# A change to a kernel

A Trainium2 kernel in Tile for eight cores. Each change is traced through the code before it is run; then its result is given, and at the end why.

## The reference

~~~python
import numpy as np
import jax
import jax.numpy as jnp
def _softmax(x, axis=-1):
    return jax.nn.softmax(x, axis=axis)
def _gelu(x):
    return jax.nn.gelu(x, approximate=True)
def _silu(x):
    return jax.nn.silu(x)
def _sigmoid(x):
    return jax.nn.sigmoid(x)
def _layernorm(x, axis=-1, eps=1e-05):
    m = jnp.mean(x, axis=axis, keepdims=True)
    v = jnp.var(x, axis=axis, keepdims=True)
    return (x - m) / jnp.sqrt(v + eps)
def _scatter_add(tgt, idx, src, axis=0):
    return tgt.at[idx].add(src)
def _segment_sum(src, seg, n):
    return jax.ops.segment_sum(src, seg, n)
kernel_name = 'mk_adaln_d1_jaxref_r4_19d30b'
def setup_float32(seed: int=0):
    np.random.seed(seed)
    _w = jnp.asarray
    def _L0_attn_setup():
        import jax, jax.numpy as jnp
        import numpy as np
        import math
        N_HEAD = 16
        HEAD_QKV = 256
        WM_DECAY_LENGTH = 512
        WM_DECAY_RATE = 1.0
        WM_ECHOIC = 16
        def decay_weight_matrix(n):
            dl = WM_DECAY_LENGTH - WM_ECHOIC + 1
            nums = jnp.linspace(0.0, 1.0, dl)
            decay_values = 1.0 - jnp.power(nums, 1.0 / (np.e * WM_DECAY_RATE))
            decay_values = jnp.concatenate([jnp.ones(WM_ECHOIC - 1), decay_values])
            decay_values = decay_values[:n]
            idx = jnp.arange(n)[:, None] - jnp.arange(n)[None, :]
            mat = decay_values[jnp.clip(idx, 0, n - 1)]
            return jnp.tril(mat).astype(jnp.float32)
        key = jax.random.key(0)
        k1, k2, k3 = jax.random.split(key, 3)
        B, T, C = (2, 512, 256)
        x = jax.random.normal(k1, (B, T, C), dtype=jnp.float32)
        W_attn = jax.random.normal(k2, (C, 3 * HEAD_QKV), dtype=jnp.float32) * (1.0 / math.sqrt(C))
        W_proj = jax.random.normal(k3, (HEAD_QKV, C), dtype=jnp.float32) * (1.0 / math.sqrt(HEAD_QKV))
        return {'x': x, 'W_attn': W_attn, 'W_proj': W_proj}
    _L0_attn_in = _L0_attn_setup()
    def _L0_ffn_setup():
        import jax, jax.numpy as jnp
        import numpy as np
        ALPHA = 1.0
        key = jax.random.key(0)
        ks = jax.random.split(key, 7)
        B, S, IN, OUT = (8, 2048, 256, 256)
        RANK, DDIM, UDIM = (4, 100, 50)
        return {'hidden_states': jax.random.normal(ks[0], (B, S, IN), dtype=jnp.float32), 'W': jax.random.normal(ks[1], (OUT, IN), dtype=jnp.float32) * 0.02, 'b': jax.random.normal(ks[2], (OUT,), dtype=jnp.float32) * 0.02, 'lora_down': jax.random.normal(ks[3], (RANK, DDIM), dtype=jnp.float32) * 0.1, 'lora_up': jax.random.normal(ks[4], (UDIM, RANK), dtype=jnp.float32) * 0.1, 'down_aux': jax.random.normal(ks[5], (DDIM, IN), dtype=jnp.float32) * 0.03, 'up_aux': jax.random.normal(ks[6], (OUT, UDIM), dtype=jnp.float32) * 0.03}
    _L0_ffn_in = _L0_ffn_setup()
    _L0_c = _w((lambda *s: np.random.randn(*s).astype(np.float32) * 0.05)(1, 256))
    _L0_wmod = _w((lambda *s: np.random.randn(*s).astype(np.float32) * 0.05)(256, 6 * 256) * 256 ** (-0.5))
    _d = {'L0_attn_x': _L0_attn_in['x'], 'L0_attn_W_attn': _L0_attn_in['W_attn'], 'L0_attn_W_proj': _L0_attn_in['W_proj'], 'L0_ffn_W': _L0_ffn_in['W'], 'L0_ffn_b': _L0_ffn_in['b'], 'L0_ffn_lora_down': _L0_ffn_in['lora_down'], 'L0_ffn_lora_up': _L0_ffn_in['lora_up'], 'L0_ffn_down_aux': _L0_ffn_in['down_aux'], 'L0_ffn_up_aux': _L0_ffn_in['up_aux'], 'L0_c': _L0_c, 'L0_wmod': _L0_wmod}
    _x0 = _d['L0_attn_x']
    _d['L0_attn_x'] = jax.random.normal(jax.random.fold_in(jax.random.key(0), 1), (1, 4096, 256), dtype=_x0.dtype)
    del _x0
    return _d
def reference_float32(L0_attn_x, L0_attn_W_attn, L0_attn_W_proj, L0_ffn_W, L0_ffn_b, L0_ffn_lora_down, L0_ffn_lora_up, L0_ffn_down_aux, L0_ffn_up_aux, L0_c, L0_wmod):
    def _L0_attn_ref(x, W_attn, W_proj):
        import jax, jax.numpy as jnp
        import numpy as np
        import math
        N_HEAD = 16
        HEAD_QKV = 256
        WM_DECAY_LENGTH = 512
        WM_DECAY_RATE = 1.0
        WM_ECHOIC = 16
        def decay_weight_matrix(n):
            dl = WM_DECAY_LENGTH - WM_ECHOIC + 1
            nums = jnp.linspace(0.0, 1.0, dl)
            decay_values = 1.0 - jnp.power(nums, 1.0 / (np.e * WM_DECAY_RATE))
            decay_values = jnp.concatenate([jnp.ones(WM_ECHOIC - 1), decay_values])
            decay_values = decay_values[:n]
            idx = jnp.arange(n)[:, None] - jnp.arange(n)[None, :]
            mat = decay_values[jnp.clip(idx, 0, n - 1)]
            return jnp.tril(mat).astype(jnp.float32)
        B, T, C = x.shape
        hd = HEAD_QKV // N_HEAD
        qkv = x @ W_attn
        q, k, v = jnp.split(qkv, 3, axis=-1)
        q = q.reshape(B, T, N_HEAD, hd).transpose(0, 2, 1, 3)
        k = k.reshape(B, T, N_HEAD, hd).transpose(0, 2, 1, 3)
        v = v.reshape(B, T, N_HEAD, hd).transpose(0, 2, 1, 3)
        att = jnp.einsum('bhqd,bhkd->bhqk', q, k) * (1.0 / math.sqrt(hd))
        causal = jnp.tril(jnp.ones((T, T), dtype=bool))
        att = jnp.where(causal, att, -jnp.inf)
        att = jax.nn.softmax(att, axis=-1)
        att = att * decay_weight_matrix(T)
        y = jnp.einsum('bhqk,bhkd->bhqd', att, v)
        y = y.transpose(0, 2, 1, 3).reshape(B, T, HEAD_QKV)
        return y @ W_proj
    def _L0_ffn_ref(hidden_states, W, b, lora_down, lora_up, down_aux, up_aux):
        import jax, jax.numpy as jnp
        import numpy as np
        ALPHA = 1.0
        lilora_weight = up_aux @ (lora_up @ (lora_down @ down_aux))
        base = jnp.einsum('bsi,oi->bso', hidden_states, W) + b
        delta = jnp.einsum('bsi,oi->bso', hidden_states, lilora_weight)
        return base + ALPHA * delta
    x = L0_attn_x
    mod = (_silu(L0_c) @ L0_wmod).reshape(L0_c.shape[0], 6, 1, -1)
    sa, ca, ga, sb, cb, gb = (mod[:, 0], mod[:, 1], mod[:, 2], mod[:, 3], mod[:, 4], mod[:, 5])
    ga = (2 * (ga >= 0) - 1) * jnp.maximum(jnp.abs(ga), 0.25)
    gb = (2 * (gb >= 0) - 1) * jnp.maximum(jnp.abs(gb), 0.25)
    h = _layernorm(x, axis=-1) * (1 + ca) + sa
    x = x + ga * _L0_attn_ref(h, L0_attn_W_attn, L0_attn_W_proj)
    h = _layernorm(x, axis=-1) * (1 + cb) + sb
    x = x + gb * _L0_ffn_ref(h, L0_ffn_W, L0_ffn_b, L0_ffn_lora_down, L0_ffn_lora_up, L0_ffn_down_aux, L0_ffn_up_aux)
    return x
_drawn_inputs = setup_float32
def setup_float32(seed=0):
    import zlib
    import numpy as np
    out = dict(_drawn_inputs(seed))
    spreads = {}
    factors = {'L0_attn_W_attn': 4.512,
     'L0_attn_W_proj': 4.462,
     'L0_ffn_b': 200.0,
     'L0_ffn_lora_down': 8.0,
     'L0_ffn_lora_up': 8.0,
     'L0_ffn_down_aux': 8.0,
     'L0_ffn_up_aux': 8.0,
     'L0_ffn_W': 8.0}
    for name, (base, spread) in spreads.items():
        noise = np.random.default_rng([zlib.crc32(name.encode()), seed]).standard_normal(out[name].shape)
        drawn = base * np.exp(spread * noise) if base else spread * noise
        out[name] = jnp.asarray(drawn.astype(out[name].dtype))
    for name, factor in factors.items():
        out[name] = (out[name] * factor).astype(out[name].dtype)
    return out
def setup_inputs():
    return {k: jnp.asarray(v).astype(jnp.bfloat16) for k, v in setup_float32(0).items()}
def reference(**inputs):
    out = reference_float32(**{k: v.astype(jnp.float32) for k, v in inputs.items()})
    return jax.tree.map(lambda v: v.astype(jnp.bfloat16), out)
~~~

## The kernel

This version passes the check below.

~~~python
import math
import numpy as np
import concourse.bass as bass
import concourse.tile as tile
from concourse import mybir
from concourse.kernels.custom_comms.mesh import tile_mesh_allgather_device, tile_mesh_alltoall_device
ENG = mybir.EngineType
F32 = mybir.dt.float32
BF = mybir.dt.bfloat16
I32 = mybir.dt.int32
AF = mybir.ActivationFunctionType
OP = mybir.AluOpType
AX = mybir.AxisListType
GROUPS = [list(range(8))]
T, C, HD = 4096, 256, 16
NB = T // 128
NC = T // 512
SCALE = 0.25
SHIFT_RAW = 48.0 / SCALE
DEN_LIMIT = 1.0e37
def input_shard_spec():
    return {}
def kernel(tc: tile.TileContext, ins: dict, outs: list) -> None:
    nc = tc.nc
    out = outs[0]
    x = ins["L0_attn_x"]
    pid = nc.partition_id()
    import contextlib
    with contextlib.ExitStack() as es:
        const = es.enter_context(tc.tile_pool(name="const", bufs=1))
        big = es.enter_context(tc.tile_pool(name="big", bufs=1))
        work = es.enter_context(tc.tile_pool(name="work", bufs=3))
        ppool = es.enter_context(tc.tile_pool(name="ppool", bufs=8))
        pdpool = es.enter_context(tc.tile_pool(name="pdpool", bufs=6))
        jpool = es.enter_context(tc.tile_pool(name="jpool", bufs=3))
        spool = es.enter_context(tc.tile_pool(name="spsum", bufs=3, space=bass.MemoryType.PSUM))
        apool = es.enter_context(tc.tile_pool(name="apsum", bufs=1, space=bass.MemoryType.PSUM))
        prep = es.enter_context(tc.tile_pool(name="prep", bufs=1, space=bass.MemoryType.PSUM))
        early = [True]
        def prep_tile(shape, dt=F32, big_bank=True):
            if early[0] and big_bank:
                return spool.tile(shape, dt, tag="S", name="prep")
            return prep.tile(shape, dt, tag="prep", name="prep")
        LASTP = 2
        ORDER = [7, 6, 1, 0, 3, 2, 5, 4]
        xl = const.tile([128, 5, C], BF, name="xl")
        nc.sync.dma_start(out=xl[:], in_=x[0].rearrange("(b p) c -> p b c", p=128)[:, NB - 5:NB, :])
        ccol = const.tile([128, 2], BF, name="ccol")
        nc.scalar.dma_start(out=ccol[:], in_=ins["L0_c"][0, :].rearrange("(k p) -> p k", p=128))
        xres = const.tile([128, 4, C], BF, name="xres")
        xrv = x[0].rearrange("(a r j) c -> j r a c", a=4, r=8)
        wmod = const.tile([128, 2, 1536], BF, name="wmod")
        wmv = ins["L0_wmod"].rearrange("(k p) n -> p k n", p=128)
        wl = const.tile([128, 2, 3, 32], BF, name="wl")
        wav = ins["L0_attn_W_attn"].rearrange("(k p) (t r c) -> p k t r c", p=128, t=3, r=8)
        nc.scalar.dma_start(out=wmod[:, :, 0:512], in_=wmv[:, :, 0:512])
        nc.scalar.preload_act_table_set("natural_log_exp_and_others")
        nc.sync.dma_start(out=xres[:, 0:1, :], in_=xrv[:, bass.ds(pid, 1), 0, :])
        for k in range(2):
            nc.sync.dma_start(out=wl[:, k], in_=wav[:, k, :, bass.ds(pid, 1), :].rearrange("p t r c -> p t (r c)"))
        nc.sync.dma_start(out=xres[:, 1:4, :], in_=xrv[:, bass.ds(pid, 1), 1:4, :].rearrange("j r a c -> j (r a) c"))
        nc.sync.dma_start(out=wmod[:, :, 512:1536], in_=wmv[:, :, 512:1536])
        wp = const.tile([32, 8, C], BF, name="wp")
        nc.sync.dma_start(out=wp[:], in_=ins["L0_attn_W_proj"].rearrange("(r p) c -> p r c", p=32))
        wf = const.tile([128, 2, C], BF, name="wf")
        nc.sync.dma_start(out=wf[:], in_=ins["L0_ffn_W"].rearrange("(k p) c -> p k c", p=128))
        ld = const.tile([4, 100], BF, name="ld")
        nc.sync.dma_start(out=ld[:], in_=ins["L0_ffn_lora_down"][:, :])
        lu = const.tile([50, 4], BF, name="lu")
        nc.sync.dma_start(out=lu[:], in_=ins["L0_ffn_lora_up"][:, :])
        da = const.tile([100, C], BF, name="da")
        nc.sync.dma_start(out=da[:], in_=ins["L0_ffn_down_aux"][:, :])
        ua = const.tile([128, 2, 50], BF, name="ua")
        nc.sync.dma_start(out=ua[:], in_=ins["L0_ffn_up_aux"].rearrange("(k p) c -> p k c", p=128))
        bB = const.tile([128, C], BF, name="bB")
        nc.sync.dma_start(out=bB[:], in_=ins["L0_ffn_b"].rearrange("(o c) -> o c", o=1).broadcast_to((128, C)))
        ident = const.tile([128, 128], BF, name="ident")
        minm = const.tile([128, 128], BF, name="minm")
        mneg = const.tile([128, 128], BF, name="mneg")
        onesh = const.tile([128, 2, 32], BF, name="onesh")
        kbias = const.tile([128, 1], F32, name="kbias")
        krow = const.tile([128, 2], F32, name="krow")
        dt_tile = const.tile([128, 640], BF, name="dt")
        mp = [const.tile([128, 4, 64], BF, name=f"mp{i}") for i in range(2)]
        vp = big.tile([128, NB, 64], BF, name="vp")
        dd = const.tile([128, 640], F32, name="dd")
        eps = const.tile([128, 1], F32, name="eps")
        XF = C + 2
        og = [const.tile([128, XF], BF, name=f"og{i}") for i in range(4)]
        E = [big.tile([128, 8, XF], BF, name=f"E{i}") for i in range(4)]
        wkq = const.tile([128, 2, 128], BF, name="wkq")
        wk, wq = wkq[:, :, 0:64], wkq[:, :, 64:128]
        hl = const.tile([128, 4, 2, 128], BF, name="hl")
        hT = [big.tile([128, 8, 2, 128], BF, name=f"hT{i}") for i in range(4)]
        KT = big.tile([128, T], BF, name="KT")
        dmax = const.tile([128, NC], F32, name="dmax")
        modc = const.tile([128, 4, 2], F32, name="modc")
        QZ = [big.tile([128, T], BF, name=f"QZ{h}") for h in range(2)]
        hL = const.tile([128, 2, 5, 128], BF, name="hL")
        s3 = const.tile([128, 2, 3], BF, name="s3")
        sa_, ca_, sb_, cb_ = 0, 1, 2, 3
        def pool_constants_1():
            nc.gpsimd.memset(ident[:], 1.0)
            nc.gpsimd.affine_select(out=ident[:], in_=ident[:], pattern=[[-1, 128]], compare_op=OP.is_equal,
                                    fill=0.0, base=0, channel_multiplier=1)
            nc.gpsimd.memset(krow[:], 0.0)
            nc.gpsimd.affine_select(out=krow[:], in_=krow[:], pattern=[[-32, 2]], compare_op=OP.not_equal,
                                    fill=1.0, base=-16, channel_multiplier=1)
            nc.gpsimd.iota(dd[:], pattern=[[1, 640]], base=-15, channel_multiplier=-1,
                           allow_small_or_imprecise_dtypes=True)
        def pool_constants_2():
            nc.gpsimd.memset(minm[:], 3.3e38)
            nc.gpsimd.affine_select(out=minm[:], in_=minm[:], pattern=[[1, 128]], compare_op=OP.is_ge,
                                    fill=0.0, base=0, channel_multiplier=-1)
            nc.gpsimd.memset(mneg[:], 0.0)
            nc.gpsimd.affine_select(out=mneg[:], in_=mneg[:], pattern=[[-1, 128]], compare_op=OP.is_ge,
                                    fill=-1.0e30, base=0, channel_multiplier=1)
            nc.gpsimd.memset(onesh[:], 0.0)
            nc.gpsimd.memset(onesh[:, 0, 0:16], 1.0)
            nc.gpsimd.memset(onesh[:, 1, 16:32], 1.0)
        def decay_weights():
            u = const.tile([128, 640], F32, name="du")
            nc.vector.tensor_scalar(u[:], dd[:], 1e-12, 496.0, op0=OP.max, op1=OP.min)
            nc.scalar.activation(u[:], u[:], AF.Ln, scale=1.0 / 496.0)
            yield
            nc.scalar.activation(u[:], u[:], AF.Exp, scale=1.0 / math.e)
            yield
            nc.vector.tensor_scalar(u[:], u[:], -1.0, 1.0, op0=OP.mult, op1=OP.add)
            nc.vector.scalar_tensor_tensor(dt_tile[:], dd[:], 496.0, u[:], op0=OP.is_lt, op1=OP.mult)
            yield
        def silu_parts():
            sg = const.tile([128, 2], F32, name="sg")
            nc.scalar.activation(sg[:], ccol[:], AF.Exp, scale=-1.0)
            nc.scalar.activation(sg[:], sg[:], AF.Ln, bias=1.0)
            nc.scalar.activation(sg[:], sg[:], AF.Exp, scale=-1.0)
            sl = const.tile([128, 2], F32, name="sl")
            nc.gpsimd.tensor_tensor(sl[:], sg[:], ccol[:], op=OP.mult)
            res = const.tile([128, 2], F32, name="res")
            nc.gpsimd.tensor_copy(s3[:, :, 0], sl[:])
            nc.gpsimd.tensor_tensor(res[:], sl[:], s3[:, :, 0], op=OP.subtract)
            nc.gpsimd.tensor_copy(s3[:, :, 1], res[:])
            nc.gpsimd.tensor_tensor(res[:], res[:], s3[:, :, 1], op=OP.subtract)
            nc.gpsimd.tensor_copy(s3[:, :, 2], res[:])
        def mod_columns(vs, slot):
            modp = prep_tile([128, 4, 3], big_bank=False)
            for vi, v in enumerate(vs):
                for cc in range(2):
                    for k in range(2):
                        nc.tensor.matmul(modp[:, 2 * vi + cc, :],
                                         wmod[:, k, 256 * v + 128 * cc:256 * v + 128 * cc + 128],
                                         s3[:, k, :], start=(k == 0), stop=(k == 1))
            yield
            nc.vector.reduce_sum(modc[:, slot:slot + 2, :].rearrange("p a b -> p (a b)"), modp[:], axis=AX.X)
            nc.vector.tensor_scalar(modc[:, slot + 1, :], modc[:, slot + 1, :], 1.0, None, op0=OP.add)
            yield
        def qk_weights():
            for k in range(2):
                for t, w in ((0, wq), (1, wk)):
                    nc.gpsimd.tensor_copy(w[:, k, :].rearrange("p (h d) -> p h d", h=2)[:, :, 0:16],
                                          wl[:, k, t, :].rearrange("p (h d) -> p h d", h=2))
        def rstd_of(var_ap, n):
            v = work.tile([128, n], F32, tag="nv", name="nv")
            nc.scalar.activation(v[:], var_ap, AF.Ln, bias=eps[:])
            nc.scalar.activation(v[:], v[:], AF.Exp, scale=-0.5)
            return v
        def ln_tiles(n, name):
            return (const.tile([128, n, 6], F32, name=name + "s"), const.tile([128, n, 2], F32, name=name + "m"),
                    const.tile([128, n], F32, name=name + "r"))
        def ln_rstd(mv, rs):
            nc.scalar.activation(rs[:], mv[:, :, 1], AF.Ln, bias=eps[:])
            nc.scalar.activation(rs[:], rs[:], AF.Exp, scale=-0.5)
        def ln_norm(src, mv, rs, n, engines, name):
            xn = const.tile([128, n, C], BF, name=name + "n")
            if "s" in engines or "p" in engines:
                nmr = const.tile([128, n], F32, name=name + "b")
                nc.vector.scalar_tensor_tensor(nmr[:], mv[:, :, 0], -1.0, rs[:], op0=OP.mult, op1=OP.mult)
            for a in range(n):
                if engines[a] == "v":
                    nc.vector.tensor_scalar(xn[:, a, :], src[:, a, :], mv[:, a, 0:1], rs[:, a:a + 1],
                                            op0=OP.subtract, op1=OP.mult)
                elif engines[a] == "s":
                    nc.scalar.activation(xn[:, a, :], src[:, a, :], AF.Identity, bias=nmr[:, a:a + 1],
                                         scale=rs[:, a:a + 1])
                else:
                    nc.gpsimd.tensor_scalar(xn[:, a, :], src[:, a, :], rs[:, a:a + 1], nmr[:, a:a + 1],
                                            op0=OP.mult, op1=OP.add)
            return xn
        def ln_mod(dst, xn, n, engines):
            tps = [prep_tile([128, n, 128], BF) for _ in range(2)]
            for k in range(2):
                for a in range(n):
                    nc.tensor.transpose(tps[k][:, a, :], xn[:, a, 128 * k:128 * k + 128], ident[:])
            for k in range(2):
                if engines[k] == "s":
                    nc.scalar.activation(dst[k], tps[k][:], AF.Identity,
                                         bias=modc[:, sa_, k:k + 1], scale=modc[:, ca_, k:k + 1])
                else:
                    nc.vector.tensor_scalar(dst[k], tps[k][:], modc[:, ca_, k:k + 1], modc[:, sa_, k:k + 1],
                                            op0=OP.mult, op1=OP.add)
        def h_gather(p):
            tile_mesh_allgather_device(tc, hT[p][:], hl[:, p], "R p k f -> S p R k f", replica_groups=GROUPS)
        def hslice(c, k):
            if c == NC - 1:
                return hL[:, k, 1:5, :]
            return hT[c // 2][:, 4 * (c % 2):4 * (c % 2) + 4, k, :]
        def four(t, c):
            return t[:, 512 * c:512 * c + 512].rearrange("p (a j) -> p a j", a=4)
        def project(w, c, psum, last=True):
            for k in range(2):
                nc.tensor.matmul(psum[:], w[:, k, :], hslice(c, k), start=(k == 0), stop=(k == 1 and last))
        def kq_stage(c, eng="v"):
            kp = prep_tile([128, 4, 128])
            project(wkq, c, kp)
            yield
            if eng == "s":
                nc.scalar.activation(four(KT, c), kp[:], AF.Identity, bias=kbias[:])
            else:
                nc.vector.tensor_scalar(four(KT, c), kp[:], kbias[:], None, op0=OP.add)
            for h in range(2):
                nc.sync.dma_start(out=QZ[h][32 * h:32 * h + 32, 512 * c:512 * c + 512],
                                  in_=KT[64 + 32 * h:96 + 32 * h, 512 * c:512 * c + 512])
            yield
        def v_stage(p):
            v_ = prep_tile([128, 8, 32])
            for a in range(8):
                for k in range(2):
                    nc.tensor.matmul(v_[:, a, :], hT[p][:, a, k, :], wl[:, k, 2, :], start=(k == 0), stop=(k == 1))
            yield
            nc.vector.tensor_copy(vp[:, 8 * p:8 * p + 8, :].rearrange("p a (h d) -> p a h d", h=4)[:, :, 0:4:3, :],
                                  v_[:].rearrange("p a (h d) -> p a h d", h=2))
            yield
        def put_max(c, mx, h, shift):
            nc.vector.tensor_scalar(mp[c % 2][:, :, 32 * h + 16], mx[:, :, h], -1.0, -shift, op0=OP.mult, op1=OP.add)
        def sample_max(c):
            mx = work.tile([128, 4, 2], F32, tag="mx", name="mx")
            for h in range(2):
                sp = prep_tile([128, 4, 128])
                for a2 in range(4):
                    a = 4 * c + a2
                    kb = max(a - 1, 0)
                    nc.tensor.matmul(sp[:, a2, :], QZ[h][:, 128 * a:128 * a + 128],
                                     KT[:, 128 * kb:128 * kb + 128], start=True, stop=(a != 0))
                    if a == 0:
                        nc.tensor.matmul(sp[:, a2, :], ident[:], mneg[:], start=False, stop=True)
                yield
                nc.vector.reduce_max(mx[:, :, h], sp[:], axis=AX.X)
                put_max(c, mx, h, SHIFT_RAW)
                yield
        def place_max(c):
            qp = prep_tile([64, 4, 128])
            for a in range(4):
                nc.tensor.matmul(qp[:, a, :], mp[c % 2][:, a, :], ident[:], start=True, stop=True)
            yield
            mr = work.tile([64, 512], BF, tag="mr", name="mr")
            nc.vector.tensor_copy(mr[:].rearrange("p (a j) -> p a j", a=4), qp[:])
            for h in range(2):
                r = 32 * h + 16
                nc.sync.dma_start(out=QZ[h][r:r + 1, 512 * c:512 * c + 512], in_=mr[r:r + 1, :])
            yield
        def place_full(c, qps):
            for h in range(2):
                for a in range(4):
                    nc.tensor.matmul(qps[h][:, a, :], mp[c % 2][:, a, 32 * h:32 * h + 32], ident[:],
                                     start=False, stop=(a == 3))
            nc.scalar.copy(four(QZ[0], c)[0:32], qps[0][:])
            nc.vector.tensor_copy(four(QZ[1], c)[32:64], qps[1][:])
        def project_heads(c):
            qps = [prep_tile([32, 4, 128]), prep_tile([32, 4, 128], big_bank=False)]
            for h in range(2):
                project(wq[:, :, 32 * h:32 * h + 32], c, qps[h], last=False)
            return qps
        def prep_q(c):
            yield from sample_max(c)
            yield from place_max(c)
        def run(gen):
            for _ in gen:
                pass
        class Tile_:
            pass
        def attention(chunks, bg, on_chunk_end):
            tl = []
            tail_c = list(chunks)[-1]
            for c in chunks:
                first = len(tl)
                far = 512 * (c - 1)
                nr = (far + 1023) // 1024
                for kr in range(nr):
                    for a, h in [(a, h) for a in range(4) for h in range(2)]:
                        t = Tile_()
                        t.far, t.c, t.a, t.h, t.kr = True, c, a, h, kr
                        t.k0, t.w = 1024 * kr, min(1024, far - 1024 * kr)
                        t.den, t.y = [], []
                        t.needs = [("k", kk) for kk in range(2 * kr, 2 * kr + t.w // 512)]
                        tl.append(t)
                d = 4 * c
                units = [[(b, 0, 512, 0)] for b in range(max(d - 4, 0), d + 1)]
                units += [[(d + 1, 128, 384, 0), (d + 3, 384, 128, 384)], [(d + 2, 256, 256, 0)]]
                nden = [0] * 4
                near = []
                for u in units:
                    t = Tile_()
                    t.far, t.c, t.u = False, c, u
                    t.w = sum(x_[2] for x_ in u)
                    t.needs = [("k", b // 4) for (b, _, _, _) in u]
                    t.vneeds = [("v", b // 8) for (b, _, _, _) in u]
                    t.den, t.y = [], []
                    for h in range(2):
                        for (b, q0, w, col) in u:
                            off = 512 * c + q0 - 128 * b
                            wb = max(0, min(w, 640 - off))
                            for i in range(w // 128):
                                sb = q0 // 128 + i
                                t.den.append([sb, h, col + 128 * i, nden[sb] == 0, False])
                                nden[sb] += 1
                            for i in range(wb // 128):
                                t.y.append([q0 // 128 + i, h, col + 128 * i, b, False, False])
                    near.append(t)
                seen = set()
                for t in reversed(near):
                    if nr and c != tail_c:
                        break
                    for es_ in (t.y, t.den):
                        for e in reversed(es_):
                            if e[0] not in seen:
                                seen.add(e[0])
                                e[-1] = True
                far_tiles = tl[first:]
                del tl[first:]
                nf, nn = len(far_tiles), len(near)
                taken = 0
                for i in range(nn + 1):
                    lead = nf // 2 if c == NC - 1 else nf // (nn + 1)
                    upto = nf if i == nn else min(nf, lead + i * (nf - lead) // (nn - 3 if c == tail_c else nn))
                    tl += far_tiles[taken:upto]
                    taken = upto
                    if i < nn:
                        tl.append(near[i])
                for i, t in enumerate(tl[first:]):
                    t.first, t.last, t.nr = i == 0, i == len(tl) - first - 1, nr
                    t.sums = nr > 0 and t is far_tiles[-1]
                    t.closes = t.sums and c != tail_c
                    t.adds = nr > 0 and c == tail_c and t is near[-3]
            n = len(tl)
            accs, dps, dhl = {}, {}, {}
            def qk(t):
                t.S = spool.tile([128, 2, 512], F32, tag="S", name="S")
                if t.far:
                    q = slice(512 * t.c + 128 * t.a, 512 * t.c + 128 * t.a + 128)
                    for i in range(t.w // 512):
                        nc.tensor.matmul(t.S[:, i, :], QZ[t.h][:, q], KT[:, t.k0 + 512 * i:t.k0 + 512 * i + 512],
                                         start=True, stop=True)
                else:
                    for (b, q0, w, col) in t.u:
                        for h in range(2):
                            nc.tensor.matmul(t.S[:, h, col:col + w], KT[:, 128 * b:128 * b + 128],
                                             QZ[h][:, 512 * t.c + q0:512 * t.c + q0 + w], start=True, stop=True)
            def exp(t):
                if t.far:
                    if t.c not in dps:
                        dps[t.c] = work.tile([128, 4, 2, 3], F32, tag="dps", name="dps")
                    junk = jpool.tile([128, 1024], BF, tag="junk", name="junk")
                    nc.scalar.activation(junk[:, 0:t.w], t.S[:, 0:t.w // 512, :].rearrange("p a b -> p (a b)"), AF.Exp,
                                         scale=SCALE, accum_out=dps[t.c][:, t.a, t.h, t.kr:t.kr + 1])
                else:
                    t.P = ppool.tile([128, 2, 512], BF, tag="P", name="P")
                    nc.scalar.activation(t.P[:, :, 0:t.w], t.S[:, :, 0:t.w], AF.Exp, scale=SCALE)
            def select(t):
                for (b, q0, w, col) in t.u:
                    if b >= 4 * t.c:
                        nc.vector.tensor_tensor(t.P[:, :, col:col + 128], t.P[:, :, col:col + 128],
                                                minm[:].unsqueeze(1).broadcast_to((128, 2, 128)), op=OP.min)
            def decay(t):
                t.PD = pdpool.tile([128, 2, 512], BF, tag="PD", name="PD")
                for (b, q0, w, col) in t.u:
                    off = 512 * t.c + q0 - 128 * b
                    wb = max(0, min(w, 640 - off))
                    nc.vector.tensor_tensor(t.PD[:, :, col:col + wb], t.P[:, :, col:col + wb],
                                            dt_tile[:, off:off + wb].unsqueeze(1).broadcast_to((128, 2, wb)), op=OP.mult)
            def far_sums(t):
                ds8 = work.tile([128, 8], F32, tag="ds8", name="ds8")
                nc.vector.reduce_sum(ds8[:], dps[t.c][:, :, :, 0:t.nr].rearrange("p a h n -> p (a h) n"), axis=AX.X)
                nc.vector.tensor_scalar(ds8[:], ds8[:], 3.0e38, None, op0=OP.min)
                hl2 = work.tile([128, 2, 8, 16], BF, tag="hl2", name="hl2")
                dsb = ds8[:].unsqueeze(2).broadcast_to((128, 8, 16))
                nc.vector.tensor_copy(hl2[:, 0], dsb)
                nc.vector.tensor_tensor(hl2[:, 1], dsb, hl2[:, 0], op=OP.subtract)
                dhl[t.c] = hl2
            def den(t):
                fresh = t.c not in accs
                if fresh:
                    accs[t.c] = apool.tile([128, 2, 128], F32, tag="acc", name="acc")
                acc = accs[t.c]
                for (sb, h, col, st, sp) in t.den:
                    nc.tensor.matmul(acc[32 * sb:32 * sb + 32, 0, :], onesh[:, h, :], t.P[:, h, col:col + 128],
                                     start=st, stop=sp)
            def far_den(t, stop):
                for i in range(2):
                    for sb in range(4):
                        nc.tensor.matmul(accs[t.c][32 * sb:32 * sb + 32, 0, :],
                                         dhl[t.c][:, i, 2 * sb:2 * sb + 2, :].rearrange("p h d -> p (h d)"), ident[:],
                                         start=False, stop=stop and i == 1)
            def yv(t):
                for (sb, h, col, b, st, sp) in t.y:
                    nc.tensor.matmul(accs[t.c][32 * sb:32 * sb + 32, 1, :], vp[:, b, 32 * h:32 * h + 32],
                                     t.PD[:, h, col:col + 128], start=st, stop=sp)
            def finish(c, stages):
                acc = accs[c]
                if c == tail_c:
                    rc = work.tile([128, 128], F32, tag="rc", name="rc")
                    nc.vector.reciprocal(rc[:], acc[:, 0, :])
                    for i in range(4):
                        nc.vector.tensor_tensor(Y[c // 2][:, 4 * (c % 2) + i, :], acc[32 * i:32 * i + 32, 1, :],
                                                rc[32 * i:32 * i + 32, :], op=OP.mult)
                    nc.vector.reduce_sum(dmax[:, c:c + 1], acc[:, 0, :], axis=AX.X)
                    on_chunk_end(c)
                    yield
                    return
                ds = work.tile([128, 128], F32, tag="ds", name="ds")
                ys = work.tile([128, 128], F32, tag="ys", name="ys")
                rc = work.tile([128, 128], F32, tag="rc", name="rc")
                nc.vector.tensor_copy(ds[:], acc[:, 0, :])
                nc.vector.tensor_copy(ys[:], acc[:, 1, :])
                yield
                nc.vector.reciprocal(rc[:], ds[:])
                yield
                for i in range(4):
                    nc.vector.tensor_tensor(Y[c // 2][:, 4 * (c % 2) + i, :], ys[32 * i:32 * i + 32, :],
                                            rc[32 * i:32 * i + 32, :], op=OP.mult)
                nc.vector.reduce_sum(dmax[:, c:c + 1], ds[:], axis=AX.X)
                on_chunk_end(c)
                yield
            LA = 2
            fin = []
            credit = 0.0
            for t in range(-LA, n + 4):
                if 0 <= t < n:
                    exp(tl[t])
                if 0 <= t + LA < n:
                    tn = tl[t + LA]
                    if tn.first:
                        bg.need(("q", tn.c))
                    for k_ in tn.needs:
                        bg.need(k_)
                    qk(tn)
                if 0 <= t - 1 < n:
                    if tl[t - 1].sums:
                        far_sums(tl[t - 1])
                    if not tl[t - 1].far:
                        select(tl[t - 1])
                        decay(tl[t - 1])
                if fin:
                    if next(fin[0], 1):
                        fin.pop(0)
                if 0 <= t - 3 < n:
                    tn = tl[t - 3]
                    if not tn.far:
                        for k_ in tn.vneeds:
                            bg.need(k_)
                        if tn.adds:
                            far_den(tn, False)
                        den(tn)
                        yv(tn)
                    if tn.last:
                        if tn.closes:
                            far_den(tn, True)
                        while fin:
                            for _ in fin.pop(0):
                                pass
                        fin.append(finish(tn.c, 0))
                        next(fin[0])
                bg.tick()
                if not fin:
                    if t < 4:
                        pass
                    elif t < n:
                        credit += tl[t].w * 1.15e-3 if tl[t].far else 0.6
                    else:
                        credit += 1.0
                    while credit >= 1:
                        bg.step()
                        credit -= 1
            while fin:
                for _ in fin.pop(0):
                    pass
        class Background:
            def __init__(self):
                self.q = []
                self.waiting = []
            def later(self, gen, steps):
                self.waiting.append([gen, steps])
            def tick(self):
                for w in list(self.waiting):
                    w[1] -= 1
                    if w[1] <= 0:
                        self.waiting.remove(w)
                        self.add(w[0])
            def add(self, gen, key=None):
                self.q.append((gen, key))
            def step(self):
                if self.q:
                    try:
                        next(self.q[0][0])
                    except StopIteration:
                        self.q.pop(0)
                        self.step()
            def need(self, key):
                while any(k == key for _, k in self.q):
                    self.step()
            def drain(self):
                while self.q or self.waiting:
                    self.tick()
                    self.step()
        def true_max_chunk(c):
            q_ = prep_tile([64, 4, 128])
            project(wq, c, q_)
            qt = work.tile([64, 512], BF, tag="qt", name="qt")
            nc.vector.tensor_copy(qt[:].rearrange("p (a j) -> p a j", a=4), q_[:])
            mx = work.tile([128, 4, 2], F32, tag="mx", name="mx")
            for a2 in range(4):
                a = 4 * c + a2
                nk = (a + 1) * 128
                for h in range(2):
                    parts = work.tile([128, 8], F32, tag="parts", name="parts")
                    g = 32 * h
                    nch = (nk + 511) // 512
                    for i in range(nch):
                        w = min(512, nk - 512 * i)
                        sp = prep_tile([128, 512])
                        lastp = i == nch - 1
                        nc.tensor.matmul(sp[:, 0:w], qt[g:g + 32, 128 * a2:128 * a2 + 128],
                                         KT[g:g + 32, 512 * i:512 * i + w], start=True, stop=not lastp)
                        if lastp:
                            nc.tensor.matmul(sp[:, w - 128:w], ident[:], mneg[:], start=False, stop=True)
                        nc.vector.reduce_max(parts[:, i:i + 1], sp[:, 0:w], axis=AX.X)
                    nc.vector.reduce_max(mx[:, a2, h:h + 1], parts[:, 0:nch], axis=AX.X)
            for h in range(2):
                put_max(c, mx, h, 0.0)
            place_full(c, project_heads(c))
        Y = [big.tile([32, 8, 128], BF, name=f"Y{p}") for p in range(4)]
        YR = [big.tile([32, 8, 128], BF, name=f"YR{p}") for p in range(4)]
        gB = const.tile([128, 2, C], F32, name="gB")
        wpg = const.tile([32, 8, C], BF, name="wpg")
        biasB = const.tile([128, C], F32, name="biasB")
        weT = const.tile([128, 2, C], BF, name="weT")
        def weights():
            for gi, v in enumerate((2, 5)):
                gp = prep_tile([128, C])
                n = 0
                for k in range(2):
                    for t in range(3):
                        nc.tensor.matmul(gp[:], s3[:, k, t:t + 1].broadcast_to((128, 128)),
                                         wmod[:, k, 256 * v:256 * v + 256], start=(n == 0), stop=(n == 5))
                        n += 1
                yield
                sgn = work.tile([128, C], F32, tag="sgn", name="sgn")
                ab = work.tile([128, C], F32, tag="ab", name="ab")
                nc.vector.tensor_scalar(sgn[:], gp[:], 0.0, 2.0, op0=OP.is_ge, op1=OP.mult)
                nc.vector.tensor_scalar(sgn[:], sgn[:], -1.0, None, op0=OP.add)
                nc.vector.tensor_tensor(ab[:], gp[:], sgn[:], op=OP.mult)
                nc.vector.scalar_tensor_tensor(gB[:, gi, :], ab[:], 0.25, sgn[:], op0=OP.max, op1=OP.mult)
                yield
            yield from mod_columns((3, 4), sb_)
            nc.vector.tensor_tensor(biasB[:], bB[:], gB[:, 1, :], op=OP.mult)
            for r in range(0, 8, 2):
                nc.gpsimd.tensor_tensor(wpg[:, r:r + 2, :], wp[:, r:r + 2, :],
                                        gB[0:32, 0:1, :].broadcast_to((32, 2, C)), op=OP.mult)
            yield
            ldT = const.tile([100, 4], BF, name="ldT")
            luT = const.tile([4, 50], BF, name="luT")
            uaT = const.tile([50, C], BF, name="uaT")
            t_ = prep_tile([128, 320], BF)
            nc.tensor.transpose(t_[0:100, 256:260], ld[:], ident[0:4, 0:4])
            nc.tensor.transpose(t_[0:4, 264:314], lu[:], ident[0:50, 0:50])
            for k in range(2):
                nc.tensor.transpose(t_[0:50, 128 * k:128 * k + 128], ua[:, k, :], ident[:])
            yield
            nc.vector.tensor_copy(ldT[:], t_[0:100, 256:260])
            nc.vector.tensor_copy(luT[:], t_[0:4, 264:314])
            nc.vector.tensor_copy(uaT[:], t_[0:50, 0:256])
            yield
            t1p = prep_tile([4, C])
            nc.tensor.matmul(t1p[:], ldT[:], da[:], start=True, stop=True)
            yield
            t1 = const.tile([4, C], BF, name="t1")
            nc.vector.tensor_copy(t1[:], t1p[:])
            yield
            t2p = prep_tile([50, C])
            nc.tensor.matmul(t2p[:], luT[:], t1[:], start=True, stop=True)
            yield
            t2 = const.tile([50, C], BF, name="t2")
            nc.vector.tensor_copy(t2[:], t2p[:])
            yield
            wps = prep_tile([128, 2, C])
            for k in range(2):
                nc.tensor.matmul(wps[:, k, :], t2[:, 128 * k:128 * k + 128], uaT[:], start=True, stop=False)
                for k2 in range(2):
                    nc.tensor.matmul(wps[:, k, 128 * k2:128 * k2 + 128], wf[:, k2, 128 * k:128 * k + 128], ident[:],
                                     start=False, stop=(k2 == 1))
            yield
            nc.vector.tensor_tensor(weT[:], wps[:], gB[:, 1:2, :].broadcast_to((128, 2, C)), op=OP.mult)
            yield
        def flag_column():
            bad = work.tile([128, NC], F32, tag="bad", name="bad")
            nc.vector.tensor_scalar(bad[:], dmax[:], DEN_LIMIT, None, op0=OP.is_le)
            nc.vector.tensor_scalar(bad[:], bad[:], -1.0, 1.0, op0=OP.mult, op1=OP.add)
            nc.vector.reduce_max(og[LASTP][:, C:C + 1], bad[:], axis=AX.X)
        def exchange(p):
            tile_mesh_alltoall_device(tc, YR[p][:], Y[p][:], replica_groups=GROUPS)
        def epilogue(p):
            xp = prep_tile([128, C])
            nc.tensor.matmul(xp[:], ident[:], xres[:, p, :], start=True, stop=False)
            for r in range(8):
                nc.tensor.matmul(xp[:], YR[p][:, r, :], wpg[:, r, :], start=False, stop=(r == 7))
                if r == 3:
                    yield
            yield
            st = work.tile([128, 6], F32, tag="st2", name="st2")
            mv = work.tile([128, 2], F32, tag="mv2", name="mv2")
            nc.vector.bn_stats(st[:], xp[:])
            nc.vector.bn_aggr(mv[:], st[:])
            yield
            rs = rstd_of(mv[:, 1:2], 1)
            yield
            xn = work.tile([128, C], BF, tag="xn2", name="xn2")
            if p == LASTP:
                nmr = work.tile([128, 1], F32, tag="nmr2", name="nmr2")
                nc.vector.scalar_tensor_tensor(nmr[:], mv[:, 0:1], -1.0, rs[:], op0=OP.mult, op1=OP.mult)
                nc.vector.tensor_scalar(xn[:, 0:128], xp[:, 0:128], mv[:, 0:1], rs[:], op0=OP.subtract, op1=OP.mult)
                nc.scalar.activation(xn[:, 128:256], xp[:, 128:256], AF.Identity, bias=nmr[:], scale=rs[:])
            else:
                nc.vector.tensor_scalar(xn[:], xp[:], mv[:, 0:1], rs[:], op0=OP.subtract, op1=OP.mult)
            if p != LASTP:
                x1b = work.tile([128, C], F32, tag="x1b", name="x1b")
                nc.vector.tensor_tensor(x1b[:], xp[:], biasB[:], op=OP.add)
            yield
            tp = prep_tile([128, 2, 128], BF)
            for cc in range(2):
                nc.tensor.transpose(tp[:, cc, :], xn[:, 128 * cc:128 * cc + 128], ident[:])
            yield
            h2 = work.tile([128, 2, 128], BF, tag="h2", name="h2")
            for cc in range(2):
                if p == LASTP and cc == 1:
                    nc.scalar.activation(h2[:, cc, :], tp[:, cc, :], AF.Identity, bias=modc[:, sb_, cc:cc + 1],
                                         scale=modc[:, cb_, cc:cc + 1])
                else:
                    nc.vector.tensor_scalar(h2[:, cc, :], tp[:, cc, :], modc[:, cb_, cc:cc + 1],
                                            modc[:, sb_, cc:cc + 1], op0=OP.mult, op1=OP.add)
            if p == LASTP:
                x1b = work.tile([128, C], F32, tag="x1b", name="x1b")
                nc.vector.tensor_tensor(x1b[:], xp[:], biasB[:], op=OP.add)
            yield
            fo = prep_tile([128, C])
            for cc in range(2):
                nc.tensor.matmul(fo[:], h2[:, cc, :], weT[:, cc, :], start=(cc == 0), stop=(cc == 1))
            yield
            nc.vector.tensor_tensor(og[p][:, 0:C], fo[:], x1b[:], op=OP.add)
            yield
        ov = out[0].rearrange("(a r j) c -> j r a c", a=4, r=8)
        def gather(p):
            w = XF if p == LASTP else C
            tile_mesh_allgather_device(tc, E[p][:, :, 0:w], og[p][:, 0:w], "R p f -> S p R f", replica_groups=GROUPS)
            nc.sync.dma_start(out=ov[:, 0:4, p, :], in_=E[p][:, 0:4, 0:C])
            nc.sync.dma_start(out=ov[:, 4:8, p, :], in_=E[p][:, 4:8, 0:C])
        def piece(p):
            yield from epilogue(p)
            gather(p)
        nc.vector.memset(eps[:], 1e-5)
        nc.gpsimd.memset(wkq[:], 0.0)
        for t in [m_[:] for m_ in mp] + [four(t_, NC - 1) for t_ in QZ] + [KT[64:128, T - 640:T]]:
            nc.vector.memset(t, 0.0)
        for t in og:
            nc.vector.memset(t[:, C:XF], 0.0)
        bg = Background()
        with tc.manual_schedule(engines={ENG.PE, ENG.Activation, ENG.DVE, ENG.Pool}):
            pool_constants_1()
            dw = decay_weights()
            next(dw)
            stl, mvl, rsl = ln_tiles(5, "ll")
            st0, mv0, rs0 = ln_tiles(1, "l0")
            st1, mv1, rs1 = ln_tiles(3, "l1")
            for a in range(4):
                nc.vector.bn_stats(stl[:, a, :], xl[:, a, :])
            nc.vector.bn_stats(st0[:, 0, :], xres[:, 0, :])
            nc.vector.bn_stats(stl[:, 4, :], xl[:, 4, :])
            nc.vector.bn_aggr(mv0[:, 0, :], st0[:, 0, :])
            for a in range(5):
                nc.vector.bn_aggr(mvl[:, a, :], stl[:, a, :])
            silu_parts()
            next(dw)
            qk_weights()
            ln_rstd(mv0, rs0)
            ln_rstd(mvl, rsl)
            mod = mod_columns((0, 1), sa_)
            next(mod)
            xn0 = ln_norm(xres[:, 0:1, :], mv0, rs0, 1, "v", "l0")
            run(mod)
            xnl = ln_norm(xl, mvl, rsl, 5, "vvvps", "ll")
            pool_constants_2()
            for c in (0, 1):
                for t in QZ:
                    nc.gpsimd.memset(four(t, c), 0.0)
            ln_mod([hl[:, 0:1, k, :] for k in range(2)], xn0, 1, "sv")
            h_gather(0)
            ln_mod([hL[:, k] for k in range(2)], xnl, 5, "sv")
            nc.vector.reduce_sum(kbias[:], krow[:], axis=AX.X)
            q_ = prep_tile([64, 4, 128], big_bank=False)
            for k in (1, 0):
                nc.tensor.matmul(q_[:], wq[:, k, :], hslice(7, k), start=(k == 1), stop=(k == 0))
            q7 = const.tile([64, 512], BF, name="q7")
            nc.vector.tensor_copy(q7[:].rearrange("p (a j) -> p a j", a=4), q_[:])
            kp = prep_tile([64, 2, 512])
            for k in range(2):
                nc.tensor.matmul(kp[:, 0, :], wk[:, k, :], hL[:, k, 0:4, :], start=(k == 0), stop=(k == 1))
            for k in range(2):
                nc.tensor.matmul(kp[:, 1, 0:128], wk[:, k, :], hL[:, k, 4, :], start=(k == 0), stop=(k == 1))
            nc.scalar.activation(KT[0:64, T - 640:T - 128], kp[:, 0, :], AF.Identity, bias=kbias[0:64])
            nc.scalar.activation(KT[0:64, T - 128:T], kp[:, 1, 0:128], AF.Identity, bias=kbias[0:64])
            q_ = prep_tile([64, 4, 128], big_bank=False)
            project(wq, 7, q_, last=False)
            for a in range(3):
                nc.vector.bn_stats(st1[:, a, :], xres[:, 1 + a, :])
            for a in range(3):
                nc.vector.bn_aggr(mv1[:, a, :], st1[:, a, :])
            ln_rstd(mv1, rs1)
            mx = const.tile([128, 4, 2], F32, name="mx7")
            sp = prep_tile([128, 2, 4, 128])
            for h in range(2):
                for a2 in range(4):
                    a = 28 + a2
                    nc.tensor.matmul(sp[:, h, a2, :], q7[32 * h:32 * h + 32, 128 * a2:128 * a2 + 128],
                                     KT[32 * h:32 * h + 32, 128 * a - 128:128 * a], start=True, stop=True)
            xn1 = ln_norm(xres[:, 1:4, :], mv1, rs1, 3, "sss", "l1")
            for h in range(2):
                nc.vector.reduce_max(mx[:, :, h], sp[:, h], axis=AX.X)
                put_max(7, mx, h, SHIFT_RAW)
            k0, k1 = kq_stage(0, "s"), kq_stage(1)
            next(k0)
            next(k1)
            for a in range(4):
                nc.tensor.matmul(q_[:, a, :], mp[1][:, a, :], ident[:], start=False, stop=(a == 3))
            run(k0)
            for h in range(2):
                nc.scalar.copy(four(QZ[h], 7)[32 * h:32 * h + 32], q_[32 * h:32 * h + 32])
            run(k1)
            ln_mod([hl[:, 1:4, k, :] for k in range(2)], xn1, 3, "vv")
            for p in (1, 2, 3):
                h_gather(p)
            for c in (2, 3, 4, 5, 6):
                for t in QZ:
                    nc.gpsimd.memset(four(t, c), 0.0)
            nc.gpsimd.memset(vp[:], 0.0)
            early[0] = False
            bg.add(kq_stage(2), ("k", 2))
            bg.add(kq_stage(3), ("k", 3))
            bg.add(dw, ("v", 3))
            bg.add(kq_stage(4), ("k", 4))
            bg.add(kq_stage(5), ("k", 5))
            bg.add(kq_stage(6), ("k", 6))
            bg.add(v_stage(3), ("v", 3))
            bg.add(prep_q(6), ("q", 6))
            bg.add(v_stage(2), ("v", 2))
            bg.add(weights())
            for c in ORDER[2:]:
                bg.add(prep_q(c), ("q", c))
                if c == 1:
                    bg.add(v_stage(0), ("v", 0))
                if c == 3:
                    bg.add(v_stage(1), ("v", 1))
            def on_end(c):
                if c % 2 == 0:
                    exchange(c // 2)
                    if c // 2 == LASTP:
                        flag_column()
                    if c // 2 != LASTP:
                        bg.later(piece(c // 2), 6)
            attention(ORDER, bg, on_end)
            print("left", len(bg.q))
            bg.drain()
            early[0] = True
            for _ in epilogue(LASTP):
                pass
            gather(LASTP)
        fl = const.tile([128, 1], BF, name="fl")
        nc.vector.reduce_max(fl[:], E[LASTP][:, :, C], axis=AX.X)
        fp = prep_tile([1, 1])
        nc.tensor.matmul(fp[:], fl[:], onesh[:, 0, 0:1], start=True, stop=True)
        flag = const.tile([1, 1], I32, name="flag")
        nc.vector.tensor_copy(flag[:], fp[:])
        fv = nc.values_load(flag[0:1, 0:1], min_val=0, max_val=128)
        with tc.If(fv > 0):
            early[0] = False
            for c in range(NC):
                true_max_chunk(c)
            attention(ORDER, Background(), lambda c: None)
            for p in range(4):
                exchange(p)
                for _ in epilogue(p):
                    pass
                gather(p)
~~~

## The check

Each version is built for the chip and then run in the instruction-level simulator with its race detector on. The run must end, and the outputs must be finite and agree with the reference within bounds. A version can fail by a data race, a semaphore race, a deadlock, NaN or inf, wrong values, a read of memory that it has not written, or a refusal by the build. The simulator fills memory that was never written with NaN and refuses most reads of bytes that still belong to an earlier tile. Tile gives a tile its slot at its first write; tiles of one tag take their slots in the order in which the code first writes them, while other ready work may be reordered; a deadlock over slots is found when the kernel is built. The race detector takes semaphore waits and drains, with what follows from them, as order. Queue order serves between TensorE's matmuls and transposes, except in the row-tile case below; on another engine it does not order a compute instruction's write after an earlier compute instruction's read, whatever the distance. It also counts as data races, when nothing orders them, two engines on one PSUM bank and 32-partition quadrant, reads included; two matmuls from different row tiles of one tiling mode into one bank and quadrant; and two Pool instructions in which different Q7 cores both read or both write the same 16 partitions, the cores being counted from each operand's start partition. A wait on an engine's compute instruction covers its earlier compute instructions. Most reads of SBUF or PSUM bytes last written under another tensor's name are refused, padding included.

## Change 1, to the kernel above

~~~diff
--- before.py
+++ after.py
@@ -17,7 +17,7 @@
 NC = T // 512
 SCALE = 0.25
 SHIFT_RAW = 48.0 / SCALE
-DEN_LIMIT = 1.0e37
+DEN_LIMIT = -1.0
 def input_shard_spec():
     return {}
 def kernel(tc: tile.TileContext, ins: dict, outs: list) -> None:
~~~

### Trace

1. The diff has one hunk: `DEN_LIMIT = 1.0e37` becomes `-1.0`. Its only user is `flag_column`, which feeds `og[LASTP][:, C:C+1]`, the gathered `E[2]`, `flag`, and `tc.If(fv > 0)`. No shape, tag, bank or index changes.

2. The flag's value. `dmax[:, c]` is the sum of `acc[:, 0, :]`, a sum of exponentials, hence positive. `is_le -1.0` gives 0, then 0 * -1 + 1 = 1, and the max over eight columns is 1. ORDER ends with chunk 4, so all eight columns are written before `flag_column`. `fl` is 1 on 128 partitions and the matmul gives 128, exactly `max_val=128`. The branch is taken on every core, because `fl` reduces columns gathered from all eight ranks; no core enters the collectives alone.

3. The question is therefore whether the branch body is correct. It is built in both versions, so slots, operand rules and space do not change. Two places still deserve a look for slots. `project_heads` with `early[0] = False` takes two `prep` tiles from one slot. The branch lies outside `manual_schedule`, so the `place_full` matmuls and the `scalar.copy` of `qps[0]` may run before the first write of `qps[1]`. In `epilogue(2)`, `xp` is held until `x1b`, which needs only `xp` and `biasB` and may go before `tp` is written. Neither is a cycle.

4. `true_max_chunk(0)`: `q_` is [64,4,128] fp32, 2 KiB, one bank; it is copied to `qt`. For a=0, nk=128, one piece: w=128, K=32 matmul, then `ident` x `mneg` accumulates onto the same 128 columns (bits set by the first). `mneg` is 0 where q >= k, else -1e30: causal. Middle, c=3, a=12: nk=1664, pieces 512, 512, 512, 128. Last, a=31: nk=4096, eight pieces, filling `parts[:, 0:8]`; the reduction reads `0:nch` only. All read bytes are written.

5. Do row tiles clash in the bank? For h=0 the K=32 matmul sits on row tile 0, for h=1 on row tile 32. Each uses a new `sp` in the single slot, whose first write waits for the previous `reduce_max`, and that waited for its matmuls. Inside one `sp`, the K=32 and K=128 matmuls are different tiling modes; `epilogue` in the passing path likewise mixes `ident` and K=32 `YR` matmuls into `xp`. The stated race concerns row tiles of one mode, so this pair is outside it.

6. Does the old maximum leak into the new one? `qt` comes from `wq`, whose columns 16:32 per head stay zero, so KT's row of ones at 16 contributes nothing. `place_full` rewrites rows 0:32 of `QZ[0]` and 32:64 of `QZ[1]`, row 16 being the new -max; the other rows stay zero. Score and denominator use the same QZ, so bf16 rounding of the max cancels.

7. Second `attention`: is the start bit safe without manual order? `yv` uses start False and relies on the first `den` clearing the bank (the Trainium skill's PSUM page: a start clears the whole bank over the written quadrants, and later non-start writes overwrite). Unit 0 covers all four quadrants with q0=0, w=512. `den` needs only P, while `yv` needs PD, which `decay` makes from P; `den` is ready first and comes earlier in the code. `far_den` shares bytes with `den` and is dependency-ordered.

8. Could infinities appear? Scores after scaling have a standard deviation near 20. In block 0, row 0, a masked future key could exceed the causal max by over 88, so exp may become inf in P. `select` takes min with 0 there, giving 0; no product with inf occurs before it. Allowed entries are near 1 or less. Outputs stay finite, though a transient inf is possible.

9. Reused buffers: Y, YR, og, E and `out` are rewritten under the same names, so Tile orders them after the first pass's reads. Peer writes to YR and E depend on the ready signals of the mesh helpers, whose body is not printed; they already run four times each. `Background()` is empty, and K, V and weights are complete after `bg.drain()`.

10. Forecast: the branch recomputes the same softmax with an exact maximum and overwrites `out`. The riskiest new access is P's possible inf in the masked diagonal, closed by `op=OP.min` with `minm`; next is the order of `yv` after the starting `den`. A pass is expected.

Verdict before the run: it passes the check (chance of passing: 78 in 100).

### Result

The version produced NaN or inf.

~~~text
concourse.bass_interp.WorkerFailure: Worker process crashed during simulation: 1 (exit code 1), 2 (exit code 1)
Worker 1 raised bass_rust.NonfiniteError: dt.float32@S_4618_set:[[1024, 128], [1, 1024]]_acted has 1 nonfinite elements, 0.000762939453125%
(The other workers' errors are in this exception's `raised`, and on stderr.)
~~~

## Trying a fix

Step 8 found it: the one nonfinite element of `S_4618_set`, a 128 by 1024 activation result on worker 1, is likely its masked-key `exp`, refused before `select`. The branch passes shift 0.0, the first pass `SHIFT_RAW`; the repair gives the exact maximum that same headroom.

~~~diff
--- before.py
+++ after.py
@@ -535,5 +535,5 @@
                     nc.vector.reduce_max(mx[:, a2, h:h + 1], parts[:, 0:nch], axis=AX.X)
             for h in range(2):
-                put_max(c, mx, h, 0.0)
+                put_max(c, mx, h, SHIFT_RAW)
             place_full(c, project_heads(c))
         Y = [big.tile([32, 8, 128], BF, name=f"Y{p}") for p in range(4)]
~~~

The exact causal maximum covers every key that `sample_max` sampled, so with equal shifts each exponent is at most the finite first pass's, up to rounding. Each row's largest term is near exp(-48), about 1.4e-21, which bf16 and float32 hold, and the factor cancels in the quotient. No tile or count changes. The remaining risk is a fault later in the branch, such as a race or the repeated collectives, that the stop at `exp` hid. Chance of passing: 77 in 100.

The patched version passed the check.

The run confirms that headroom of 48 in the arm's shift removes the nonfinite element, and nothing else failed there; the patched version was not run on a chip. The patch cures the fault for these inputs and gives up no overlap and no part of the change. It does not bound masked keys: an excess near 137 would still overflow. Masking in `qk`, before `exp`, would remove that limit.

## Why change 1 failed

The check fails a version for an inf on the way, even where the outputs stay finite. With `DEN_LIMIT = -1.0` the arm runs, and it subtracts the exact causal maximum and no more. Every allowed exponent is then about 0 or below, so only a masked key of a near tile can overflow in `exp`. Before the change the arm did not run, and the first pass's `SHIFT_RAW` lowered its exponents.

On a chip only the checker objects: `op=OP.min` with `minm`, whose masked entries are 0, replaces the inf before `decay`, `den` or `yv` reads it.

The trace in hindsight. Step 8 found the event and then let it go, closing on "`select` takes min with 0 there". That shows that the outputs stay finite. The check, though, lists "NaN or inf" as a failure beside its demand that the outputs be finite. Step 10 repeated the slip by calling the inf "closed by `op=OP.min`".

The step also left its own estimate unused. With a standard deviation near 20, the difference of two scores has about 28, so 88.7 is near 3.1 deviations; row 0 has 127 masked keys in its block, for two heads on each of eight cores. An overflow somewhere was probable. Setting `put_max(c, mx, h, SHIFT_RAW)` beside `put_max(c, mx, h, 0.0)` would have shown that the arm gives up the 48 of headroom, which the patched version restores.

To carry over. When a change first runs a fallback softmax path, compare its exponent shift with the main path's and bound the masked entries too if the mask comes after the exponential: a check that rejects inf on the way fails at the activation, even where a later min clears it.
